# A change to a kernel

A Trainium2 kernel in raw Bass. Each change is traced through the code before it is run; then its result is given, and at the end why.

## The inputs

From the reference program:

~~~python
kernel_name = 'mk_seq_preln_d4_jaxref_r8_07a5ff'
~~~

The reference program's inputs, by name, type and shape:

~~~text
L0_attn_x: float32 [16, 256, 128]
L0_attn_Wqkv: float32 [384, 128]
L0_attn_Wproj: float32 [128, 128]
L0_attn_bproj: float32 [128]
L0_ffn_w_gate: int32 [384, 128]
L0_ffn_w_up: int32 [384, 128]
L0_ffn_w_down: int32 [128, 384]
L1_attn_Wqkv: float32 [128, 384]
L1_attn_bqkv: float32 [384]
L1_attn_Wout: float32 [128, 128]
L1_attn_bout: float32 [128]
L1_ffn_router_w: float32 [16, 128]
L1_ffn_correction_bias: float32 [16]
L1_ffn_gate_w: float32 [16, 128, 32]
L1_ffn_up_w: float32 [16, 128, 32]
L1_ffn_down_w: float32 [16, 32, 128]
L1_ffn_shared_gate_w: float32 [256, 128]
L1_ffn_shared_up_w: float32 [256, 128]
L1_ffn_shared_down_w: float32 [128, 256]
L2_attn_in_proj_w: float32 [128, 128]
L2_attn_conv_w: float32 [128, 1, 4]
L2_attn_conv_b: float32 [128]
L2_attn_W_q: float32 [128, 128]
L2_attn_W_k: float32 [128, 128]
L2_attn_W_v: float32 [128, 128]
L2_attn_W_alpha: float32 [128, 128]
L2_attn_b_alpha: float32 [128]
L2_attn_W_beta: float32 [128, 128]
L2_attn_b_beta: float32 [128]
L2_attn_out_proj_w: float32 [128, 128]
L2_ffn_W1: float32 [512, 128]
L2_ffn_b1: float32 [512]
L2_ffn_W2: float32 [128, 512]
L2_ffn_b2: float32 [128]
L3_attn_Wr: float32 [128, 2]
L3_attn_br: float32 [2]
L3_attn_step_bias: float32 [3]
L3_attn_ln1_g: float32 [128]
L3_attn_ln1_b: float32 [128]
L3_attn_ln2_g: float32 [128]
L3_attn_ln2_b: float32 [128]
L3_attn_ls1: float32 [128]
L3_attn_ls2: float32 [128]
L3_attn_Wqkv: float32 [128, 384]
L3_attn_Wout: float32 [128, 128]
L3_attn_Wgate: float32 [128, 128]
L3_attn_Win_ssm: float32 [128, 256]
L3_attn_conv_w: float32 [128, 1, 4]
L3_attn_conv_b: float32 [128]
L3_attn_Wout_ssm: float32 [128, 128]
L3_attn_Wg: float32 [128, 8]
L3_attn_W1: float32 [8, 128, 256]
L3_attn_W2: float32 [8, 256, 128]
L3_attn_W3: float32 [8, 128, 256]
L3_ffn_router_kernel_DE: float32 [128, 8]
L3_ffn_kernel_gating_EDF: float32 [8, 128, 256]
L3_ffn_kernel_up_EDF: float32 [8, 128, 256]
L3_ffn_kernel_down_EFD: float32 [8, 256, 128]
~~~

## The kernel

This version passes the check below. Parts that the changes do not touch are left out, as marked.

~~~python
from contextlib import ExitStack
import numpy as np
import concourse.bass as bass
from concourse import mybir
F32 = mybir.dt.float32
F32R = mybir.dt.float32r
BF16 = mybir.dt.bfloat16
I32 = mybir.dt.int32
ALU = mybir.AluOpType
ACT = mybir.ActivationFunctionType
AX = mybir.AxisListType
P = 128
BATCH, T, C = 16, 256, 128
# ... lines 14 to 16 left out
H, HD = 16, 8
# ... lines 18 to 39 left out
        self.sem, self.per, self.base = sem, per, base
    def at(self, it, k=None):
        return self.base + it * self.per + (self.per if k is None else k)
# ... lines 43 to 59 left out
        self.ps = ctx.enter_context(nc.psum_tensor("ps", [P, 8, 512], F32))
        self.X = self.sb("X", [P, TILES, C])
        self.XT = self.sb("XT", [P, TILES * P])
# ... lines 63 to 70 left out
        at = 4096
# ... lines 72 to 86 left out
        self.logits = self.sb("logits", [P, TILES, 16])
# ... lines 88 to 94 left out
    def sb(self, name, shape, dt=F32):
# ... lines 96 to 109 left out
        at, views = 0, {}
# ... lines 111 to 116 left out
        out, at = [], 0
# ... lines 118 to 145 left out
class Norm:
    def __init__(self, k, tiles, bank, router=None, tail_t=None, scale=None, shift=None, src=None):
        self.k, self.J, self.bank, self.router, self.tail_t = k, tiles, bank, router, tail_t
# ... lines 149 to 164 left out
    def normalise(self, dve, it):
        k = self.k
        dve.wait_ge(self.e["rstd_ready"].sem, self.e["rstd_ready"].at(it))
        if begun(it):
            dve.wait_ge(self.e["turned"].sem, self.e["turned"].at(it - 1))
# ... lines 170 to 183 left out
    def pool_keep(self, pool, it):
        k = self.k
        pool.wait_ge(self.e["xt_ready"].sem, self.e["xt_ready"].at(it))
        k.step(pool)
        pool.tensor_copy(k.XT[:, bass.ts(it, self.J * P)], self.tail_t).then_inc(self.e["kept"].sem, 1)
# ... lines 189 to 192 left out
    def pe(self, pe, it):
        k = self.k
        pe.wait_ge(self.e["xn_ready"].sem, self.e["xn_ready"].at(it))
        if begun(it):
            pe.wait_ge(self.e["xt_ready"].sem, self.e["xt_ready"].at(it - 1))
        for j in range(self.J):
            ins = pe.transpose(k.ps[:, self.bank, j * P:(j + 1) * P], k.xn[:, j, :], k.w["const"]["ident"])
        ins.then_inc(self.e["turned"].sem, 1)
    def pe_route(self, pe, it):
        k = self.k
        pe.wait_ge(self.e["xt_ready"].sem, self.e["xt_ready"].at(it))
        if begun(it):
            pe.wait_ge(self.e["logits_read"].sem, self.e["logits_read"].at(it - 1))
        n = self.router.shape[1]
        for j in range(self.J):
            ins = pe.matmul(k.ps[:, self.bank, j * n:(j + 1) * n], self.tail_t[:, j * P:(j + 1) * P], self.router,
                            start=True, stop=True)
        ins.then_inc(self.e["logits_ready"].sem, 1)
    def act(self, act, it):
        k = self.k
        act.wait_ge(self.e["turned"].sem, self.e["turned"].at(it))
        src = k.ps[:, self.bank, 0:self.J * P]
        if self.router is not None:
            if begun(it):
                act.wait_ge(self.e["kept"].sem, self.e["kept"].at(it - 1))
            if begun(it):
                act.wait_ge(self.e["logits_ready"].sem, self.e["logits_ready"].at(it - 1))
# ... lines 220 to 222 left out
        if self.scale is None:
            act.activation(dst, src, ACT.Copy).then_inc(self.e["xt_ready"].sem, 1)
        else:
            act.activation(dst, src, ACT.Identity, bias=self.shift, scale=self.scale).then_inc(self.e["xt_ready"].sem, 1)
    def act_route(self, act, it):
        k = self.k
        n = self.router.shape[1]
        act.wait_ge(self.e["logits_ready"].sem, self.e["logits_ready"].at(it))
        for j in range(self.J):
            ins = act.activation(k.logits[:, it * self.J + j, 0:n], k.ps[:, self.bank, j * n:(j + 1) * n], ACT.Copy)
        ins.then_inc(self.e["logits_read"].sem, 1)
def phase_setup(k):
    nc = k.nc
    ln = Norm(k, 4, 0)
    def sp(sp):
        for name in ("const", "l0"):
            sp.dma_start(k.wload[name], k.dram[name]).then_inc(k.arrive[name], 16)
        sp.dma_start(k.X[:, :, :], k.dram["x"]).then_inc(k.arrive["x"], 16)
# ... lines 241 to 265 left out
def phase_linear_attention(k):
    nc, ps, w, cst = k.nc, k.ps, k.w["l0"], k.w["const"]
    e = k.signals(NBLK, xs_ready=1, q_ready=1, kv_ready=1, neg_ready=2, exp_ready=2, phi_ready=1, v_ready=1,
                  prod_ready=1, bd_ready=1, out_ready=1, norm_ready=1, proj_ready=1, proj_read=1)
    ln = Norm(k, 4, 7)
# ... lines 271 to 277 left out
    def pool(pool):
        pool.memset(vb[:, :, 128:129], 1.0)
        def body(it, late):
# ... lines 281 to 283 left out
            pool.tensor_copy(xs, k.XT[:, bass.ts(it, BLK)]).then_inc(e["xs_ready"].sem, 1)
            late()
        over_late(pool, NBLK, body, lambda it: ln.pool(pool, it))
    def pe(pe):
        pe.wait_ge(k.arrive["l0"], 16)
        def body(it, late):
            if begun(it):
                pe.wait_ge(e["phi_ready"].sem, e["phi_ready"].at(it - 1))
            pe.matmul(ps[:, 0, :], w["wq"], k.XT[:, bass.ts(it, BLK)], start=True, stop=True).then_inc(e["q_ready"].sem, 1)
# ... lines 293 to 299 left out
            pe.wait_ge(e["v_ready"].sem, e["v_ready"].at(it))
# ... lines 301 to 307 left out
        def late(it, stage):
# ... lines 309 to 316 left out
            if stage == 1:
                pe.wait_ge(e["norm_ready"].sem, e["norm_ready"].at(it))
                if begun(it):
                    pe.wait_ge(e["proj_read"].sem, e["proj_read"].at(it - 1))
# ... lines 321 to 326 left out
    def act(act):
        def body(it, late):
# ... lines 329 to 335 left out
            act.activation(vb[:, :, 0:128].rearrange("p (b t) c -> p b t c", b=2), kpart(128),
                           ACT.Copy).then_inc(e["v_ready"].sem, 1)
            late()
        over_late(act, NBLK, body, lambda it: ln.act(act, it))
    def dve(dve):
# ... lines 341 to 363 left out
        def late(it, stage):
# ... lines 365 to 373 left out
            if stage == 1:
                dve.wait_ge(e["proj_ready"].sem, e["proj_ready"].at(it))
                dve.tensor_tensor(tmp, ps[:, 6, :].rearrange("p (j c) -> p j c", c=P),
                                  w["bproj"].rearrange("p (a c) -> p a c", a=1).broadcast_to([P, 4, P]),
                                  ALU.add).then_inc(e["proj_read"].sem, 1)
# ... lines 379 to 387 left out
def phase_ffn(k, w, chunks, per_y, func=ACT.Silu, b1=None, comb_t=None, routed=0, comb=None, finish=None, ln=None,
              pre=None, store=None):
    nc, ps = k.nc, k.ps
# ... lines 391 to 397 left out
    read, normed, turned, routes = (1, 4, 6, 8) if outs > 1 else (-1, 1, 2, 4)
# ... lines 399 to 454 left out
    def act(act):
# ... lines 456 to 480 left out
        def late(it, stage):
            if ln and stage == 0:
                ln.act(act, it)
            if ln and stage == 1 and ln.router is not None:
                ln.act_route(act, it)
# ... lines 486 to 546 left out
def row4(ap, n=4):
    return ap.rearrange("p (a c) -> p a c", a=1).broadcast_to([P, n, ap.shape[1]])
def pick_first_max(dve, v, code, work, picked):
    top, eq = work
    n, m = v.shape[1], v.shape[2]
    dve.tensor_reduce(top[:, 0:n], v, AX.X, ALU.max)
# ... lines 553 to 557 left out
    dve.tensor_reduce(top[:, n:2 * n], eq, AX.X, ALU.max)
# ... lines 559 to 565 left out
def spread_last(ap, m):
    return ap.rearrange("p (n a) -> p n a", a=1).broadcast_to([P, ap.shape[1], m])
def phase_route_groups(k, comb_t):
    nc, ps, cst, w = k.nc, k.ps, k.w["const"], k.w["l1f"]
    e = k.signals(1, bounded=1, score_exp=1, combined=1)
    t = k.signals(NBLK, staged=1, comb_turned=1, comb_kept=1)
    expn, score, sb, eq, picked, sel, top, gs, g1, g2, geq, stage = k.carve(
        (32, 16), (32, 16), (32, 16), (32, 16), (32, 16), (32, 16), (256,), (32, 4), (32, 4), (32, 4), (32, 4), (4, 16))
    def act(act):
        act.wait_ge(e["bounded"].sem, e["bounded"].at(0))
        act.activation(expn, expn, ACT.Exp, scale=-1.0).then_inc(e["score_exp"].sem, 1)
        def body(it):
            act.wait_ge(t["comb_turned"].sem, t["comb_turned"].at(it))
            act.activation(comb_t[0:16, bass.ts(it, BLK)], ps[0:16, 0, :], ACT.Copy).then_inc(t["comb_kept"].sem, 1)
        over(act, NBLK, body)
    def pe(pe):
        pe.wait_ge(e["combined"].sem, e["combined"].at(0))
        def body(it):
# ... lines 584 to 586 left out
            for j in range(4):
                ins = pe.transpose(ps[0:16, 0, j * P:(j + 1) * P], stage[:, j, :], cst["ident"])
# ... lines 589 to 598 left out
    def dve(dve):
        dve.wait_ge(k.arrive["l1f"], 16)
        dve.tensor_scalar(expn, k.logits[:, :, :], EXP_MIN, None, ALU.max).then_inc(e["bounded"].sem, 1)
# ... lines 602 to 609 left out
        dve.tensor_copy(sel, sb)
        dve.tensor_reduce(gs.rearrange("p n g -> p (n g)"), four(sb), AX.X, ALU.max)
        dve.drain()
        pick_first_max(dve, four(sel), cst["code4"], (top, four(eq)), four(picked))
        dve.tensor_reduce(g1.rearrange("p n g -> p (n g)"), four(sel), AX.X, ALU.max)
# ... lines 615 to 617 left out
        pick_first_max(dve, gs, cst["code4"], (top, geq), g1)
        pick_first_max(dve, gs, cst["code4"], (top, geq), g2)
# ... lines 620 to 624 left out
        dve.memset(sel, 0.0)
        dve.drain()
        for _ in range(4):
            pick_first_max(dve, sb, cst["code16"], (top, eq), picked)
            dve.tensor_tensor(sel, sel, picked, ALU.add)
            dve.drain()
        dve.tensor_tensor(sel, sel, score, ALU.mult)
        dve.drain()
        dve.tensor_reduce(top[:, 0:TILES], sel, AX.X, ALU.add)
# ... lines 634 to 638 left out
        dve.tensor_tensor(k.combine[:, :, :], sel, spread_last(top[:, TILES:2 * TILES], 16),
                          ALU.mult).then_inc(e["combined"].sem, 1)
    k.add_phase(pe=pe, act=act, dve=dve, pool=pool)
def phase_route_two(k, renormalise):
    cst = k.w["const"]
    e = k.signals(1, shifted=1, prob_exp=1)
    v, p, eq, picked, sel, top, pair = k.carve((32, 8), (32, 8), (32, 8), (32, 8), (32, 8), (128,), (2, 32))
    code8 = cst["code16"][:, 8:16]
# ... lines 647 to 654 left out
    def dve(dve):
        dve.tensor_reduce(top[:, 0:TILES], k.logits[:, :, 0:8], AX.X, ALU.max)
        dve.drain()
        dve.tensor_tensor(v, k.logits[:, :, 0:8], spread_last(top[:, 0:TILES], 8),
                          ALU.subtract).then_inc(e["shifted"].sem, 1)
        dve.wait_ge(e["prob_exp"].sem, e["prob_exp"].at(0))
        dve.tensor_reduce(top[:, 0:TILES], v, AX.X, ALU.add)
# ... lines 662 to 667 left out
        if soft:
            dve.tensor_reduce(pair[:, 0, :], p, AX.X, ALU.max)
        dve.drain()
        pick_first_max(dve, v, code8, (top, eq), sel)
        if soft:
            dve.tensor_reduce(pair[:, 1, :], v, AX.X, ALU.max)
# ... lines 674 to 676 left out
        if soft:
# ... lines 678 to 684 left out
            dve.tensor_tensor(sel, sel, spread_last(pair[:, 1, :], 8), ALU.mult)
            dve.tensor_tensor(picked, picked, spread_last(pair[:, 0, :], 8), ALU.mult)
            dve.drain()
            dve.tensor_tensor(k.combine[:, :, 0:8], sel, picked, ALU.add)
        else:
            dve.tensor_tensor(sel, sel, picked, ALU.add)
            dve.drain()
            dve.tensor_tensor(sel, sel, p, ALU.mult)
            dve.drain()
            dve.tensor_reduce(top[:, 0:TILES], sel, AX.X, ALU.add)
# ... lines 695 to 699 left out
            dve.tensor_tensor(k.combine[:, :, 0:8], sel, spread_last(top[:, TILES:2 * TILES], 8), ALU.mult)
# ... lines 701 to 707 left out
def phase_attention(k, name, w, biased, causal, finish, ln):
    nc, ps, cst = k.nc, k.ps, k.w["const"]
    e = k.signals(BATCH, qk_ready=1, qk_high=2, qk_split=2, nat_ready=8, max_ready=8, comb_ready=2, mt_turned=2,
                  mt_kept=2, st_ready=8, prob_ready=8, pv_done=4, v_ready=1, v_kept=1, o_kept=1, o_turned=1,
                  heads_ready=1, heads_turned=1, heads_kept=1, proj_ready=1, proj_read=1)
    spread = k.signals(BATCH // 2, qk_even_front=128, qk_even_back=128, qk_odd_front=128, qk_odd_back=128)
    prep = k.signals(1, bias_here=512, wout_here=256)
    PT, on, oT, tmp = k.carve((2, 4, 512), (2, 128), (256,), (2, 128), base=k.scr)
    Vp, ob = k.carve((2, 8, 96), (512,), base=k.scr2[:, 6144:8704])
    wqk, wo, rd = k.carve((2, 128), (128,), (4, 8), base=k.scr2[:, 8960:9728])
    nf, bqk = k.carve((2, 2, 8), (2,), base=k.small[:, 0:64])
    vh = Vp.rearrange("p b a (h c) -> p b a h c", h=2)
    qa, ka, split, mt, comb, sel = k.carve((2, 4, 256), (2, 4, 256), (2, 4, 256), (2, 256), (2, 2, 4, 32), (2, 2, 128),
                                           base=k.scr_r)
    i100, mnat = k.mpack[:, 0:128], k.mpack[:, 128:640]
    steps = [(b, s) for b in range(-2, BATCH + 1) for s in range(8)]
    def has(c):
        return 0 <= c < BATCH
    def here(c, half):
        return spread["qk_" + ("even", "odd")[c % 2] + ("_front", "_back")[half]]
# ... lines 728 to 731 left out
    def sp(sp):
        sp.wait_ge(k.arrive[name], 16)
        for n, src in enumerate(("bq", "bk")):
            for r in range(4):
                for g in range(4):
                    at = 64 * (g // 2) + 16 * r + g % 2
                    if biased:
# ... lines 739 to 743 left out
        for c in range(BATCH):
            for half in range(2):
                if half == 0:
                    sp.wait_ge(e["qk_split"].sem, e["qk_split"].at(c))
                if has(c - 2):
                    sp.wait_ge(e["st_ready"].sem, e["st_ready"].at(c - 2, 4 * half + 4))
                sig = here(c, half)
                for n, dst, parts in ((0, qa, (0, 0, 1, 1)), (1, ka, (2, 3, 2, 3))):
                    for slot in range(4):
                        sp.dma_start(dst[slot:P:4, c % 2, 2 * half:2 * half + 2, :].bitcast(F32),
                                     split[64 * half:64 * half + 64, c % 2, parts[slot], :].bitcast(F32)).then_inc(sig.sem, 16)
    def pool(pool):
        pool.wait_ge(k.arrive[name], 16)
        pool.memset(Vp, 0.0)
# ... lines 758 to 761 left out
        for n, src in enumerate(("wq", "wk")):
            four = w[src].rearrange("p (r h g s d) -> p h r d g s", r=4, h=2, g=2, s=4)
            for half in range(2):
                pool.tensor_scalar(wqk[:, n, 64 * half:64 * half + 64].rearrange("p (r d g) -> p r d g", r=4, g=2),
                                   four[:, half, :, :, :, 0], float(HD) ** -0.5 if n == 0 else 1.0, None, ALU.mult)
        pool.drain()
        for par in range(2):
            for at in (0, 32):
                pool.memset(vh[:, par, :, :, at + HD:at + 2 * HD], 1.0)
        if biased:
            pool.wait_ge(prep["bias_here"].sem, prep["bias_here"].at(0))
            pool.tensor_scalar(bqk[:, 0:1], bqk[:, 0:1], float(HD) ** -0.5, None, ALU.mult)
# ... lines 774 to 776 left out
        def combined(c, half):
            pool.wait_ge(e["max_ready"].sem, e["max_ready"].at(c, 4 * half + 4))
            if has(c - 1):
                pool.wait_ge(e["mt_turned"].sem, e["mt_turned"].at(c - 1, half + 1))
            k.step(pool)
            four = nf[:, half].rearrange("p q (a c) -> p q a c", a=1).broadcast_to([P, 2, 4, 8])
            pool.tensor_copy(comb[:, half, :, :, 0:8], four)
            pool.drain()
            pool.tensor_tensor(comb[:, half, :, :, 8:16], four, comb[:, half, :, :, 0:8].bitcast(F32),
                               ALU.subtract).then_inc(e["comb_ready"].sem, 1)
        for b in range(-1, BATCH + 1):
            if has(b):
                combined(b, 1)
            if has(b - 1):
                ln.pool_rstd(pool, b - 1)
            if has(b + 1):
                combined(b + 1, 0)
            if has(b - 1):
                ln.pool_keep(pool, b - 1)
    def pe(pe):
        pe.wait_ge(k.ready[name], 1)
        pe.wait_ge(k.ready[name + "_sel"], 1)
        pe.wait_ge(prep["wout_here"].sem, prep["wout_here"].at(0))
        pe.wait_ge(k.arrive["mask"], 16)
        pe.wait_ge(k.arrive["l1f"], 16)
        def turned_scores(b, s, turn):
            g, x, half, par = s // 2, s % 2, s // 4, b % 2
            pair = (2 * x, 2 * x + 1)
# ... lines 805 to 832 stand in the diff
            g, x, par = p // 2, p % 2, c % 2
            if turn == 0:
# ... lines 835 to 881 stand in the diff
        def project(c):
            if has(c - 2):
# ... lines 884 to 891 stand in the diff
            ins.then_inc(e["qk_ready"].sem, 1)
        def turn_maxima(c, half):
            pe.wait_ge(e["comb_ready"].sem, e["comb_ready"].at(c, half + 1))
            if half:
# ... lines 896 to 905 stand in the diff
            ins.then_inc(e["mt_turned"].sem, 1)
        def project_out(c):
            pe.wait_ge(e["heads_kept"].sem, e["heads_kept"].at(c))
            for t in range(2):
# ... lines 910 to 928 stand in the diff
                if has(b):
# ... lines 930 to 959 stand in the diff
            g, x = s // 2, s % 2
            act.wait_ge(e["st_ready"].sem, e["st_ready"].at(b, s + 1))
            if g >= 2:
# ... lines 963 to 969 stand in the diff
            if has(c - 2):
                act.wait_ge(here(c, 0).sem, here(c, 0).at(c // 2 - 1))
                act.wait_ge(here(c, 1).sem, here(c, 1).at(c // 2 - 1))
            for n in range(2):
                act.activation(split[:, c % 2, 2 * n, :], ps[:, 7, n * 256:n * 256 + 256], ACT.Identity,
# ... lines 975 to 980 stand in the diff
        def keep_values(c):
            act.wait_ge(e["v_ready"].sem, e["v_ready"].at(c))
            if has(c - 2):
# ... lines 984 to 990 stand in the diff
            if has(c - 1):
                act.wait_ge(e["o_turned"].sem, e["o_turned"].at(c - 1))
            act.activation(ob, ps[:, 6, :], ACT.Copy).then_inc(e["o_kept"].sem, 1)
        def keep_heads(c):
            act.wait_ge(e["heads_turned"].sem, e["heads_turned"].at(c))
# ... lines 996 to 1021 stand in the diff
        code = tmp[:, 0, 0:8]
        for gm in range(2):
            dve.tensor_reduce(code[:, 2 * gm:2 * gm + 1], rows_of(4 * gm), AX.X, ALU.add)
            dve.tensor_reduce(code[:, 2 * gm + 1:2 * gm + 2], rows_of(4 * gm + 8), AX.X, ALU.add)
        dve.tensor_reduce(code[:, 4:5], cst["ident"][:, 16:128:32], AX.X, ALU.add)
        dve.drain()
        for gm in range(2):
            dve.tensor_tensor(code[:, 5 + gm:6 + gm], code[:, 2 * gm:2 * gm + 1], code[:, 2 * gm + 1:2 * gm + 2], ALU.add)
        dve.drain()
        for gm in range(2):
            dve.tensor_copy(sel[:, gm, 0, :], code[:, 5 + gm:6 + gm].broadcast_to([P, P]))
            dve.tensor_scalar(sel[:, gm, 1, :], code[:, 5 + gm:6 + gm].broadcast_to([P, P]), code[:, 4:5], None, ALU.add)
        dve.drain().then_inc(k.ready[name + "_sel"], 1)
        dve.wait_ge(k.ready[name], 1)
        def maxima(c, p):
            half, at = p // 4, 4 * ((p // 2) % 2) + 2 * (p % 2)
            dve.wait_ge(e["nat_ready"].sem, e["nat_ready"].at(c, p + 1))
# ... lines 1039 to 1045 stand in the diff
                dve.wait_ge(here(c, 0).sem, here(c, 0).at(c // 2 - 1))
                dve.wait_ge(here(c, 1).sem, here(c, 1).at(c // 2 - 1))
            dve.wait_ge(e["qk_high"].sem, e["qk_high"].at(c))
            for n in range(2):
                dve.scalar_tensor_tensor(split[:, c % 2, 2 * n + 1, :], ps[:, 7, n * 256:n * 256 + 256], bqk[:, n:n + 1],
                                         split[:, c % 2, 2 * n, :].bitcast(F32), ALU.add,
                                         ALU.subtract).then_inc(e["qk_split"].sem, 1)
        def normalised(c):
# ... lines 1054 to 1060 stand in the diff
                ins = dve.tensor_tensor(on.rearrange("p t (a m d) -> p m t a d", m=2, d=HD)[:, m],
                                        turned[:, 2 * m:2 * m + 2, :, 0, :],
                                        rd[:, 2 * m:2 * m + 2, :].rearrange("p t (a u) -> p t a u", u=1).broadcast_to(
                                            [P, 2, 8, HD]), ALU.mult)
            ins.then_inc(e["heads_ready"].sem, 1)
        for b, s in steps:
            if has(nat_of(b, s)[0]):
# ... lines 1068 to 1076 stand in the diff
            if s == 6 and has(b - 1):
                ln.normalise(dve, b - 1)
    k.add_phase(pool=pool, pe=pe, act=act, dve=dve, sp=sp)
def conv_taps(dve, c, x, cw, cb):
    dve.tensor_scalar(c, x, cw[:, 3:4], cb, ALU.mult, ALU.add)
    for n in range(1, 4):
        dve.drain()
        dve.scalar_tensor_tensor(c[:, :, n:T], x[:, :, 0:T - n], cw[:, 3 - n:4 - n], c[:, :, n:T], ALU.mult, ALU.add)
    dve.drain()
def two(ap):
    return ap.rearrange("p (s t) -> p s t", s=2)
def phase_delta_inputs(k, qkv, alpha, beta):
    nc, ps, w = k.nc, k.ps, k.w["l2a"]
    e = k.signals(NBLK, xp_ready=1, conv_ready=1, conv_gate=1, xc_ready=1, five_ready=1, gates_ready=1,
                  gates_kept=1, squares=1, norms_ready=1, inverse_norms=1, five_read=1)
    c, sg, xc, gz, sq, n2, rn, ab = k.carve(
        (512,), (512,), (512,), (2, 4, 128), (4, 256), (4, 4), (4, 4), (16,))
    def pe(pe):
        pe.wait_ge(k.arrive["l2a"], 16)
        def body(it, late):
            if begun(it):
                pe.wait_ge(e["conv_ready"].sem, e["conv_ready"].at(it - 1))
            pe.matmul(ps[:, 0, :], w["win"], k.XT[:, bass.ts(it, BLK)], start=True,
# ... lines 1100 to 1128 left out
    def dve(dve):
# ... lines 1130 to 1138 left out
        def late(it):
# ... lines 1140 to 1143 left out
            dve.tensor_reduce(n2.rearrange("p a b -> p (a b)"), sq.rearrange("p a (b d) -> p (a b) d", d=64), AX.X, ALU.add)
# ... lines 1145 to 1147 left out
            dve.tensor_reduce(ab, gz.rearrange("p a j (h d) -> p (a j h) d", d=64), AX.X, ALU.add)
# ... lines 1149 to 1168 left out
def phase_decays(k, alpha, la, gam):
    ps, cst = k.ps, k.w["const"]
# ... lines 1171 to 1178 left out
    def pe(pe):
        pe.wait_ge(e["logs"].sem, e["logs"].at(0))
        flat = la.rearrange("p t h -> p (t h)")
        pe.matmul(ps[:, 0, 0:64], cst["upinc"], flat, start=True, stop=True)
        pe.matmul(ps[:, 0, 64:128], cst["gt"], flat, start=True, stop=True).then_inc(e["log_sums"].sem, 1)
    k.add_phase(dve=dve, act=act, pe=pe)
def phase_delta_rule(k, qkv, beta, la, gam):
    nc, ps, cst, w = k.nc, k.ps, k.w["const"], k.w["l2a"]
    LV = 7
    e = k.signals(NBLK, copied=1, values_copied=1, carried_kept=1, qk_turned=1, qk_kept=1, gt_ready=1, ratio_sum=1, ratio_exp=1, ratio_ready=1,
                  tri_ready=1, lx_ready=2 * LV, lx_masked=2 * LV, upd_ready=2 * LV, x_grown=2 * LV, u0_ready=1,
                  u0_kept=1, s_ready=1, s_kept=1, carry_ready=1, rhs_ready=1, u1_ready=1, u1_kept=1, o_ready=1,
                  o_kept=1, o_turned=1, oT_kept=1, proj_ready=1, proj_read=1)
    ln = Norm(k, 4, 7)
    nat, kqT, ratio = k.carve((4, 4, 128), (4, 3, 128), (8, 128))
    s2 = k.scr2
    at = [0]
    def more(*shape):
        n = int(np.prod(shape))
        v = s2[:, at[0]:at[0] + n]
        at[0] += n
        names = "abcd"[:len(shape)]
        if len(shape) == 1:
            return v
        return v.rearrange("p (" + " ".join(names) + ") -> p " + " ".join(names), **dict(zip(names[1:], shape[1:])))
# ... lines 1204 to 1206 left out
    U, S, R, QS, O, oT, kqc = more(4, 128), more(2, 128), more(2, 128), more(2, 128), more(4, 128), more(512,), more(2, 2, 128)
    bv = nat[:, :, 3, :]
    wkt = more(4, 128)
    assert at[0] <= s2.shape[1], at
# ... lines 1211 to 1214 left out
    def pool(pool):
        def body(it, late):
# ... lines 1217 to 1224 left out
            for j in range(4):
# ... lines 1226 to 1228 left out
                for h in range(2):
                    ins = pool.tensor_tensor(slg[:, unit(j, h), :], cst["gt"],
# ... lines 1231 to 1233 left out
            pool.tensor_tensor(ratio, ratio, row4(cst["upinc"], 8), ALU.mult).then_inc(e["ratio_ready"].sem, 1)
# ... lines 1235 to 1251 left out
    def pe(pe):
        def body(it, late):
            pe.wait_ge(e["copied"].sem, e["copied"].at(it))
            for t in range(4):
                for n in range(3):
                    ins = pe.transpose(ps[:, t, n * P:(n + 1) * P], nat[:, t, n, :], cst["ident"])
            ins.then_inc(e["qk_turned"].sem, 1)
            late(0)
            for t in range(4):
                for h in range(2):
                    ins = pe.matmul(ps[:, 4 + h, t * P:(t + 1) * P], slg[:, unit(t, h), :], cst["upinc"],
# ... lines 1263 to 1274 left out
            for l in range(LV):
                for hf in range(2):
                    if l:
                        pe.wait_ge(e["x_grown"].sem, e["x_grown"].at(it, 2 * (l - 1) + hf + 1))
                    for n in range(4):
                        un = 4 * hf + n
                        rhs = Xm[:, un, :] if l else cst["ident"]
                        ins = pe.matmul(ps[:, 3 * hf, n * P:(n + 1) * P], tri[:, un, 0, :], rhs, start=True, stop=True)
                    ins.then_inc(e["lx_ready"].sem, 1)
                for hf in range(2):
                    pe.wait_ge(e["lx_masked"].sem, e["lx_masked"].at(it, 2 * l + hf + 1))
                    for n in range(4):
# ... lines 1287 to 1290 left out
                        ins = pe.matmul(ps[:, 3 * hf + 2, n * P:(n + 1) * P], T1[:, un, :],
                                        XTm[:, un, :] if l else cst["ident"], start=True, stop=True)
# ... lines 1293 to 1298 left out
        def late(it, stage):
            if stage == 0:
                pe.wait_ge(e["values_copied"].sem, e["values_copied"].at(it))
                if begun(it):
                    pe.wait_ge(e["proj_read"].sem, e["proj_read"].at(it - 1))
                for b in range(2):
                    for h in range(2):
                        ins = pe.matmul(ps[:, 6, b * P + 64 * h:b * P + 64 * h + 64], XTm[:, unit(2 * b, h), :],
                                        bv[:, 2 * b, hs(h)], start=True, stop=True)
                ins.then_inc(e["u0_ready"].sem, 1)
            if stage == 1:
                if begun(it):
                    pe.wait_ge(ln.e["xt_ready"].sem, ln.e["xt_ready"].at(it - 1))
# ... lines 1312 to 1315 left out
            if stage == 2:
# ... lines 1317 to 1335 left out
                pe.wait_ge(e["o_kept"].sem, e["o_kept"].at(it))
                for t in range(4):
                    ins = pe.transpose(ps[:, 7, t * P:(t + 1) * P], O[:, t, :], cst["ident"])
                ins.then_inc(e["o_turned"].sem, 1)
# ... lines 1340 to 1347 left out
    def act(act):
        def body(it, late):
# ... lines 1350 to 1354 left out
            act.activation(kqT.rearrange("p t n c -> p t (n c)"), ps[:, 0:4, 0:384], ACT.Copy).then_inc(e["qk_kept"].sem, 1)
# ... lines 1356 to 1362 left out
        def late(it, stage):
            if stage == 0:
                act.wait_ge(e["u0_ready"].sem, e["u0_ready"].at(it))
                act.activation(U.rearrange("p (b c) d -> p c b d", c=2)[:, 0], tiles4(ps[:, 6, 0:256]),
                               ACT.Copy).then_inc(e["u0_kept"].sem, 1)
            if stage == 1:
                act.wait_ge(e["u1_ready"].sem, e["u1_ready"].at(it))
                act.activation(U.rearrange("p (b c) d -> p c b d", c=2)[:, 1], tiles4(ps[:, 7, 0:256]),
                               ACT.Copy).then_inc(e["u1_kept"].sem, 1)
                act.wait_ge(e["o_turned"].sem, e["o_turned"].at(it))
                act.activation(oT, ps[:, 7, :], ACT.Copy).then_inc(e["oT_kept"].sem, 1)
                ln.act(act, it)
        over_staged(act, NBLK, body, late, 2)
    def dve(dve):
        def body(it, late):
# ... lines 1378 to 1388 left out
            for l in range(LV):
                mask = cst["lvl"][:, l * P:(l + 1) * P]
# ... lines 1391 to 1396 left out
                for hf in range(2):
                    us = slice(4 * hf, 4 * hf + 4)
                    dve.wait_ge(e["upd_ready"].sem, e["upd_ready"].at(it, 2 * l + hf + 1))
                    if l == 0:
                        dve.tensor_tensor(Xm[:, us, :], row4(cst["ident"]), T1[:, us, :], ALU.subtract)
                        ins = dve.tensor_tensor(XTm[:, us, :], row4(cst["ident"]), tiles4(ps[:, 3 * hf + 2, :]), ALU.subtract)
# ... lines 1403 to 1412 left out
        def late(it, stage):
            if stage == 0:
                dve.wait_ge(e["s_ready"].sem, e["s_ready"].at(it))
                dve.tensor_tensor(S, tiles4(ps[:, 7, 0:256]), row4(cst["bd64"], 2), ALU.mult).then_inc(e["s_kept"].sem, 1)
# ... lines 1417 to 1424 left out
                dve.tensor_tensor(R, bv.rearrange("p (b c) d -> p c b d", c=2)[:, 1], R, ALU.subtract).then_inc(e["rhs_ready"].sem, 1)
# ... lines 1426 to 1430 left out
                dve.drain().then_inc(e["o_kept"].sem, 1)
            if stage == 1:
# ... lines 1433 to 1435 left out
                dve.drain().then_inc(e["proj_read"].sem, 1)
# ... lines 1437 to 1441 left out
def phase_ternary(k, names):
    ps, cst, w = k.ps, k.w["const"], k.w["l2f"]
# ... lines 1444 to 1473 left out
def phase_mix_inputs(k, xp, ssm, gate, wsum, rest):
    nc, ps, w, cst = k.nc, k.ps, k.w["l3a"], k.w["const"]
# ... lines 1476 to 1479 left out
    def pool(pool):
        def body(it):
# ... lines 1482 to 1484 left out
            pool.tensor_copy(xs, k.XT[:, bass.ts(it, BLK)]).then_inc(e["xs_ready"].sem, 1)
# ... lines 1486 to 1563 left out
def eight_layers(nc, dram):
    with ExitStack() as ctx:
        k = Kernel(nc, ctx, dram)
        region = lambda at, n: k.region[:, at:at + n * TILES].rearrange("p (t c) -> p t c", t=TILES)
        X = k.X
# ... lines 1569 to 1584 left out
        def add_attention(dve, it, y, tmp, e):
            dve.tensor_tensor(tmp, y, row4(k.w["l1a"]["bout"], 2), ALU.add).then_inc(e["proj_read"].sem, 1)
# ... lines 1587 to 1590 left out
        tail_t = k.scr2[:, 8704:8960]
# ... lines 1592 to 1614 left out
        def blend(dve, it, y, tmp, e):
            tl = bass.ts(it, 2)
            dve.tensor_tensor(tmp, y, gate[:, tl, :], ALU.mult).then_inc(e["proj_read"].sem, 1)
# ... lines 1618 to 1653 left out
        def store(e):
            def sp(sp):
                def body(it):
                    sp.wait_ge(e["rows_done"].sem, e["rows_done"].at(it))
                    sp.dma_start(dram["out"][:, bass.ts(it, 4), :], X[:, bass.ts(it, 4), :]).then_inc(k.stored, 16)
# ... lines 1659 to 1681 left out
    ln = Norm(k, 4, 7, scale=w["g1"], shift=w["be1"], src=lambda t: xp[:, t, :])
# ... lines 1683 to 1747 left out
def layout(x):
# ... lines 1749 to 1754 left out
    w["l1a"] = dict(wq=heads_four(qkv[:, 0:128]), wk=heads_four(qkv[:, 128:256]), wv=qkv[:, 256:384],
                    wout=heads_halves(g("L1_attn_Wout")), bq=heads_four_bias(b[0:128]), bk=heads_four_bias(b[128:256]),
                    bv=rows(b[256:384]), bout=rows(g("L1_attn_bout")))
# ... lines 1758 to 1802 left out
~~~

## The check

Each version is built for the chip and then run in the instruction-level simulator with its race detector on. The run must end, and the outputs must be finite and agree with the reference within bounds. A version can fail by a data race, a semaphore race, a deadlock, NaN or inf, wrong values, a read of memory that it has not written, or a refusal by the build. The simulator fills memory that was never written with NaN and refuses most reads of bytes that still belong to an earlier tile.

## Change 1, to the kernel above

~~~diff
--- before.py
+++ after.py
@@ -805,28 +805,28 @@
             if turn == 0:
                 if s % 4 == 0:
                     pe.wait_ge(e["mt_kept"].sem, e["mt_kept"].at(b, half + 1))
-                if s >= 2:
-                    pe.wait_ge(e["prob_ready"].sem, e["prob_ready"].at(b, s - 1))
+                if s:
+                    pe.wait_ge(e["prob_ready"].sem, e["prob_ready"].at(b, s))
                 elif has(b - 1):
-                    pe.wait_ge(e["prob_ready"].sem, e["prob_ready"].at(b - 1, s + 7))
+                    pe.wait_ge(e["prob_ready"].sem, e["prob_ready"].at(b - 1))
             if turn in (1, 2):
                 kt = turn - 1
                 for r in pair:
                     t = slice(32 * r, 32 * r + 32)
-                    pe.matmul(ps[:, 2 + r, kt * 256:kt * 256 + 256], ka[t, par, g, kt * P:kt * P + P], qa[t, par, g, :],
+                    pe.matmul(ps[:, 4 + r % 2, kt * 256:kt * 256 + 256], ka[t, par, g, kt * P:kt * P + P], qa[t, par, g, :],
                               start=(kt == 0), stop=False, skip_group_check=True)
             if turn == 3:
                 for kt in range(2):
                     for r in pair:
                         t = slice(32 * r, 32 * r + 32)
-                        ins = pe.matmul(ps[:, 2 + r, kt * 256:kt * 256 + 256], sel[t, g % 2, kt, :], mt[t, half, :],
+                        ins = pe.matmul(ps[:, 4 + r % 2, kt * 256:kt * 256 + 256], sel[t, g % 2, kt, :], mt[t, half, :],
                                         start=False, stop=not causal, skip_group_check=True)
                 if not causal:
                     ins.then_inc(e["st_ready"].sem, 1)
             if turn == 4 and causal:
                 for r in pair:
                     for kt in range(2):
-                        ins = pe.matmul(ps[:, 2 + r, kt * 384:kt * 384 + P], mnat[:, 0:P], i100,
+                        ins = pe.matmul(ps[:, 4 + r % 2, kt * 384:kt * 384 + P], mnat[:, 0:P], i100,
                                         start=False, stop=True, skip_group_check=True)
                 ins.then_inc(e["st_ready"].sem, 1)
         def scores(c, p, turn):
@@ -835,47 +835,49 @@
                 if p % 4 == 0:
                     sig = here(c, p // 4)
                     pe.wait_ge(sig.sem, sig.at(c // 2))
-                if p:
-                    pe.wait_ge(e["max_ready"].sem, e["max_ready"].at(c, p))
+                if p >= 2:
+                    pe.wait_ge(e["max_ready"].sem, e["max_ready"].at(c, p - 1))
                 elif has(c - 1):
-                    pe.wait_ge(e["max_ready"].sem, e["max_ready"].at(c - 1))
+                    pe.wait_ge(e["max_ready"].sem, e["max_ready"].at(c - 1, p + 7))
             if turn in (1, 2):
                 qt = turn - 1
                 for a in range(2):
                     t = slice(32 * (2 * x + a), 32 * (2 * x + a) + 32)
-                    ins = pe.matmul(ps[:, a, qt * 256:qt * 256 + 256], qa[t, par, g, qt * P:qt * P + P], ka[t, par, g, :],
+                    ins = pe.matmul(ps[:, 2 * x + a, qt * 256:qt * 256 + 256], qa[t, par, g, qt * P:qt * P + P], ka[t, par, g, :],
                                     start=(qt == 0), stop=not causal, skip_group_check=True)
                 if turn == 2 and not causal:
                     ins.then_inc(e["nat_ready"].sem, 1)
             if turn == 4 and causal:
                 for a in range(2):
-                    pe.matmul(ps[:, a, 0:256], i100, mnat[:, 0:256], start=False, stop=True, skip_group_check=True)
-                    ins = pe.matmul(ps[:, a, 384:512], i100, mnat[:, 384:512], start=False, stop=True, skip_group_check=True)
+                    pe.matmul(ps[:, 2 * x + a, 0:256], i100, mnat[:, 0:256], start=False, stop=True, skip_group_check=True)
+                    ins = pe.matmul(ps[:, 2 * x + a, 384:512], i100, mnat[:, 384:512], start=False, stop=True,
+                                    skip_group_check=True)
                 ins.then_inc(e["nat_ready"].sem, 1)
-        def values(c, g):
-            pe.wait_ge(e["prob_ready"].sem, e["prob_ready"].at(c, 2 * g + 2))
-            if g == 0:
-                pe.wait_ge(e["v_kept"].sem, e["v_kept"].at(c))
-                if has(c - 1):
-                    pe.wait_ge(e["heads_ready"].sem, e["heads_ready"].at(c - 1))
+        def values(c, g, kt):
+            if kt == 0:
+                pe.wait_ge(e["prob_ready"].sem, e["prob_ready"].at(c, 2 * g + 2))
+                if g == 0:
+                    pe.wait_ge(e["v_kept"].sem, e["v_kept"].at(c))
+                    if has(c - 1):
+                        pe.wait_ge(e["o_kept"].sem, e["o_kept"].at(c - 1))
             at, col = at_window(g), 256 * (g % 2)
-            for kt in range(2):
-                for r in range(4):
-                    ins = pe.matmul(ps[32 * r:32 * r + 32, 6, col:col + 256], Vp[:, c % 2, 4 * kt + r, at:at + 32],
-                                    PT[:, g % 2, r, kt * 256:kt * 256 + 256], start=(g == 0 and kt == 0),
-                                    stop=(g >= 2 and kt == 1), tile_position=(0, 32 * r), skip_group_check=True)
-            ins.then_inc(e["pv_done"].sem, 1)
+            for r in range(4):
+                ins = pe.matmul(ps[32 * r:32 * r + 32, 6, col:col + 256], Vp[:, c % 2, 4 * kt + r, at:at + 32],
+                                PT[:, g % 2, r, kt * 256:kt * 256 + 256], start=(g == 0 and kt == 0),
+                                stop=(g >= 2 and kt == 1), tile_position=(0, 32 * r), skip_group_check=True)
+            if kt:
+                ins.then_inc(e["pv_done"].sem, 1)
         def turn_values(c):
             pe.wait_ge(e["o_kept"].sem, e["o_kept"].at(c))
-            for n in range(4):
-                ins = pe.transpose(ps[:, 6, n * P:(n + 1) * P], ob[:, n * P:(n + 1) * P], cst["ident"])
-            ins.then_inc(e["o_turned"].sem, 1)
-        def turn_heads(c):
-            pe.wait_ge(e["heads_ready"].sem, e["heads_ready"].at(c))
             if has(c + 1):
                 pe.wait_ge(e["mt_kept"].sem, e["mt_kept"].at(c + 1, 2))
             if has(c - 1):
                 pe.wait_ge(ln.e["logits_read"].sem, ln.e["logits_read"].at(c - 1))
+            for n in range(4):
+                ins = pe.transpose(ps[:, 7, n * P:(n + 1) * P], ob[:, n * P:(n + 1) * P], cst["ident"])
+            ins.then_inc(e["o_turned"].sem, 1)
+        def turn_heads(c):
+            pe.wait_ge(e["heads_ready"].sem, e["heads_ready"].at(c))
             for t in range(2):
                 ins = pe.transpose(ps[:, 7, t * P:(t + 1) * P], on[:, t, :], cst["ident"])
             ins.then_inc(e["heads_turned"].sem, 1)
@@ -884,8 +886,10 @@
                 pe.wait_ge(e["mt_kept"].sem, e["mt_kept"].at(c - 2, 1))
             if has(c - 1):
                 pe.wait_ge(e["qk_split"].sem, e["qk_split"].at(c - 1))
+            if has(c - 2):
+                pe.wait_ge(e["v_kept"].sem, e["v_kept"].at(c - 2))
             if has(c - 4):
-                pe.wait_ge(ln.e["logits_read"].sem, ln.e["logits_read"].at(c - 4))
+                pe.wait_ge(ln.e["xt_ready"].sem, ln.e["xt_ready"].at(c - 4))
             x = k.XT[:, c * 256:c * 256 + 256]
             for n in range(2):
                 ins = pe.matmul(ps[:, 7, n * 256:n * 256 + 256], wqk[:, n, :], x, start=True, stop=True)
@@ -896,10 +900,17 @@
                 if has(c + 2):
                     pe.wait_ge(e["qk_split"].sem, e["qk_split"].at(c + 2))
                 if has(c - 2):
-                    pe.wait_ge(ln.e["logits_read"].sem, ln.e["logits_read"].at(c - 2))
-                pe.wait_ge(e["mt_kept"].sem, e["mt_kept"].at(c, 1))
+                    pe.wait_ge(ln.e["xt_ready"].sem, ln.e["xt_ready"].at(c - 2))
+                pe.wait_ge(e["v_kept"].sem, e["v_kept"].at(c))
             else:
-                pe.wait_ge(e["v_kept"].sem, e["v_kept"].at(c))
+                if has(c - 2):
+                    pe.wait_ge(e["proj_read"].sem, e["proj_read"].at(c - 2))
+                if has(c - 1):
+                    pe.wait_ge(e["mt_kept"].sem, e["mt_kept"].at(c - 1, 2))
+                if has(c - 3):
+                    pe.wait_ge(ln.e["logits_read"].sem, ln.e["logits_read"].at(c - 3))
+                if has(c + 1):
+                    pe.wait_ge(e["qk_split"].sem, e["qk_split"].at(c + 1))
             for qt in range(2):
                 ins = pe.transpose(ps[:, 7, qt * P:qt * P + P],
                                    comb[:, half, qt].rearrange("p a c -> p (a c)").bitcast(F32), cst["ident"])
@@ -910,19 +921,21 @@
                 ins = pe.matmul(ps[:, 7, t * P:(t + 1) * P], oT[:, t * P:(t + 1) * P], wo, start=True, stop=True)
             ins.then_inc(e["proj_ready"].sem, 1)
         def project_values(c):
-            if has(c - 2):
-                pe.wait_ge(e["proj_read"].sem, e["proj_read"].at(c - 2))
+            for t in range(2):
+                out = ps[:, 7, 256 + t * P:256 + (t + 1) * P]
+                ins = pe.matmul(out, k.XT[:, c * 256 + t * P:c * 256 + t * P + P], w["wv"], start=True, stop=not biased)
+                if biased:
+                    ins = pe.matmul(out, cst["upinc"][0:1, :], w["bv"][0:1, :], start=False, stop=True)
+            ins.then_inc(e["v_ready"].sem, 1)
+        def route(c):
+            pe.wait_ge(ln.e["xt_ready"].sem, ln.e["xt_ready"].at(c))
             if has(c - 1):
-                pe.wait_ge(e["mt_kept"].sem, e["mt_kept"].at(c - 1, 2))
-            if has(c + 1):
-                pe.wait_ge(e["qk_split"].sem, e["qk_split"].at(c + 1))
-            for t in range(2):
-                ins = pe.matmul(ps[:, 7, t * P:(t + 1) * P], k.XT[:, c * 256 + t * P:c * 256 + t * P + P], w["wv"],
-                                start=True, stop=not biased)
-                if biased:
-                    ins = pe.matmul(ps[:, 7, t * P:(t + 1) * P], cst["upinc"][0:1, :], w["bv"][0:1, :], start=False,
-                                    stop=True)
-            ins.then_inc(e["v_ready"].sem, 1)
+                pe.wait_ge(ln.e["logits_read"].sem, ln.e["logits_read"].at(c - 1))
+            n = ln.router.shape[1]
+            for j in range(2):
+                ins = pe.matmul(ps[:, 7, 256 + j * n:256 + (j + 1) * n], ln.tail_t[:, j * P:(j + 1) * P], ln.router,
+                                start=True, stop=True)
+            ins.then_inc(ln.e["logits_ready"].sem, 1)
         for b, s in steps:
             c, p = nat_of(b, s)
             for turn in range(5):
@@ -930,30 +943,29 @@
                     turned_scores(b, s, turn)
                 if has(c):
                     scores(c, p, turn)
-            if s == 0 and has(b - 2):
-                ln.pe_route(pe, b - 2)
             if s == 1 and has(b + 2):
                 project(b + 2)
             if s == 2 and has(b):
                 turn_maxima(b, 1)
-            if s == 2 and has(b - 1):
+            if s == 2 and has(b - 2):
+                route(b - 2)
+            if s == 3 and has(b - 1):
                 turn_values(b - 1)
-            if s == 3 and has(b - 1):
+            if s == 4 and has(b - 1):
                 turn_heads(b - 1)
-            if s == 4 and has(b - 1):
+            if s == 5 and has(b - 1):
                 project_out(b - 1)
-            if s == 5 and has(b + 1):
-                project_values(b + 1)
             if s == 6 and has(b + 1):
                 turn_maxima(b + 1, 0)
+                project_values(b + 1)
             if s == 7 and has(b - 1):
                 if has(b + 1):
-                    pe.wait_ge(e["mt_kept"].sem, e["mt_kept"].at(b + 1, 1))
+                    pe.wait_ge(e["v_kept"].sem, e["v_kept"].at(b + 1))
                 pe.wait_ge(e["proj_read"].sem, e["proj_read"].at(b - 1))
                 ln.pe(pe, b - 1)
-            if s % 2 and has(b if s > 1 else b - 1):
-                values(*((b, s // 2 - 1) if s > 1 else (b - 1, 3)))
-        ln.pe_route(pe, BATCH - 1)
+            if has(b if s > 1 else b - 1):
+                values(*((b, s // 2 - 1, s % 2) if s > 1 else (b - 1, 3, s)))
+        route(BATCH - 1)
     def act(act):
         act.wait_ge(k.ready[name], 1)
         def exponentials(b, s):
@@ -963,7 +975,7 @@
                 act.wait_ge(e["pv_done"].sem, e["pv_done"].at(b, g - 1))
             elif has(b - 1):
                 act.wait_ge(e["pv_done"].sem, e["pv_done"].at(b - 1, g + 3))
-            act.activation(PT[:, g % 2, 2 * x:2 * x + 2, :], ps[:, 2 + 2 * x:4 + 2 * x, :],
+            act.activation(PT[:, g % 2, 2 * x:2 * x + 2, :], ps[:, 4:6, :],
                            ACT.Exp).then_inc(e["prob_ready"].sem, 1)
         def high(c):
             act.wait_ge(e["qk_ready"].sem, e["qk_ready"].at(c))
@@ -975,6 +987,10 @@
                                bias=bqk[:, n:n + 1]).then_inc(e["qk_high"].sem, 1)
         def keep_maxima(c, half):
             act.wait_ge(e["mt_turned"].sem, e["mt_turned"].at(c, half + 1))
+            if half == 0:
+                act.wait_ge(e["v_ready"].sem, e["v_ready"].at(c))
+            elif has(c - 2):
+                act.wait_ge(ln.e["logits_ready"].sem, ln.e["logits_ready"].at(c - 2))
             if has(c - 1):
                 act.wait_ge(e["st_ready"].sem, e["st_ready"].at(c - 1, 4 * half + 4))
             act.activation(mt[:, half, :], ps[:, 7, 0:256], ACT.Copy).then_inc(e["mt_kept"].sem, 1)
@@ -984,7 +1000,7 @@
                 act.wait_ge(e["pv_done"].sem, e["pv_done"].at(c - 2))
             for m in range(2):
                 ins = act.activation(vh[:, c % 2, :, m, :].rearrange("p a (n c) -> p a n c", c=16)[:, :, 0:3:2, 0:HD],
-                                     ps[:, 7, 0:256].rearrange("p (a n m d) -> p m a n d", n=2, m=2, d=HD)[:, m], ACT.Copy)
+                                     ps[:, 7, 256:512].rearrange("p (a n m d) -> p m a n d", n=2, m=2, d=HD)[:, m], ACT.Copy)
             ins.then_inc(e["v_kept"].sem, 1)
         def keep_sums(c):
             act.wait_ge(e["pv_done"].sem, e["pv_done"].at(c))
@@ -996,26 +1012,30 @@
             if has(c - 1):
                 act.wait_ge(e["proj_ready"].sem, e["proj_ready"].at(c - 1))
             act.activation(oT, ps[:, 7, 0:256], ACT.Copy).then_inc(e["heads_kept"].sem, 1)
+        def keep_logits(c):
+            act.wait_ge(ln.e["logits_ready"].sem, ln.e["logits_ready"].at(c))
+            n = ln.router.shape[1]
+            act.activation(k.logits[:, 2 * c:2 * c + 2, 0:n], ps[:, 7, 256:256 + 2 * n].rearrange("p (j n) -> p j n", n=n),
+                           ACT.Copy).then_inc(ln.e["logits_read"].sem, 1)
         for b, s in steps:
             if has(b):
                 exponentials(b, s)
-            if s == 0 and has(b - 2):
-                ln.act_route(act, b - 2)
             if s == 1 and has(b + 2):
                 high(b + 2)
             if s == 1 and has(b - 1):
                 keep_sums(b - 1)
             if s == 2 and has(b):
                 keep_maxima(b, 1)
-            if s == 3 and has(b - 1):
+            if s == 2 and has(b - 2):
+                keep_logits(b - 2)
+            if s == 4 and has(b - 1):
                 keep_heads(b - 1)
-            if s == 5 and has(b + 1):
-                keep_values(b + 1)
             if s == 6 and has(b + 1):
                 keep_maxima(b + 1, 0)
+                keep_values(b + 1)
             if s == 7 and has(b - 1):
                 ln.act(act, b - 1)
-        ln.act_route(act, BATCH - 1)
+        keep_logits(BATCH - 1)
     def dve(dve):
         dve.wait_ge(k.arrive["const"], 16)
         rows_of = lambda at: cst["ident"][:, at:at + 100:33]
@@ -1039,7 +1059,7 @@
             if p % 4 == 0 and has(c - 1):
                 dve.wait_ge(e["comb_ready"].sem, e["comb_ready"].at(c - 1, half + 1))
             dve.tensor_reduce(nf[:, half, :, at:at + 2].rearrange("p q a -> p a q"),
-                              ps[:, 0:2, :].rearrange("p a (q s) -> p a q s", q=2), AX.X, ALU.max,
+                              ps[:, 2 * (p % 2):2 * (p % 2) + 2, :].rearrange("p a (q s) -> p a q s", q=2), AX.X, ALU.max,
                               negate=True).then_inc(e["max_ready"].sem, 1)
         def low(c):
             if has(c - 2):
@@ -1054,7 +1074,7 @@
             dve.wait_ge(e["o_turned"].sem, e["o_turned"].at(c))
             if has(c - 1):
                 dve.wait_ge(e["heads_turned"].sem, e["heads_turned"].at(c - 1))
-            turned = ps[:, 6, :].rearrange("p (n a u d) -> p n a u d", a=8, u=2, d=HD)
+            turned = ps[:, 7, :].rearrange("p (n a u d) -> p n a u d", a=8, u=2, d=HD)
             dve.reciprocal(rd, turned[:, :, :, 1, 0])
             dve.drain()
             for m in range(2):
@@ -1068,9 +1088,9 @@
                 maxima(*nat_of(b, s))
             if s == 1 and has(b + 2):
                 low(b + 2)
-            if s == 2 and has(b - 1):
+            if s == 3 and has(b - 1):
                 normalised(b - 1)
-            if s == 4 and has(b - 1):
+            if s == 5 and has(b - 1):
                 dve.wait_ge(e["proj_ready"].sem, e["proj_ready"].at(b - 1))
                 finish(dve, b - 1, ps[:, 7, 0:256].rearrange("p (t c) -> p t c", c=P), tmp, e)
                 ln.stats(dve, b - 1)
~~~

### Trace

1. Hunks in order.
 - `turned_scores`: outputs move from banks `2 + r` to `4 + r % 2`; the prob_ready wait goes from s-1 to s.
 - `scores`: banks `a` become `2 * x + a`; the max_ready wait loosens by one step.
 - `values`: one kt per call; waits o_kept(c-1) instead of heads_ready(c-1).
 - `turn_values`: bank 6 to bank 7, taking over the mt_kept and logits_read waits of `turn_heads`.
 - `project`, `turn_maxima`, `project_values` (now columns 256:512 of bank 7) and the new `route`: new bank 7 waits.
 - PE schedule: route at s=2, turn_values s=3, turn_heads s=4, project_out s=5, project_values s=6, values at every s.
 - ACT: exponentials read banks 4:6; `keep_maxima` gains waits; `keep_values` reads columns 256:512; new `keep_logits`.
 - DVE: maxima read `2 * (p % 2)`; normalised reads bank 7 at s=3; finish runs at s=5.

2. Natural scores, banks 0-3. For p=0, x=0 gives banks 0,1; for p=1, banks 2,3. DVE reads `2 * (p % 2)`, the same pair. Is the reuse covered? p=2 waits max_ready(c,1), the reader of p=0. p=7 waits 6, the reader of p=5. p=0 of the next c waits `at(c - 1, 7)`, the reader of p=6; p=1 waits 8, the reader of p=7. Each is the last reader of that pair. Row tile 2x+a writes only bank 2x+a, so different row tiles do not share a bank. Closed.

3. Turned scores, banks 4,5. At s=0 r=0,1 goes to banks 4,5; at s=1 r=2,3 reuses them after prob_ready(b,1), exactly exponentials(b,0). For s=0 of the next b, `at(b - 1)` means all 8. Exponentials write PT slots 2x:2x+2 from `ps[:, 4:6, :]`, so r=2x lands in slot 2x. The kt=0 `start` clears the bank's bits, kt=1 overwrites, and turn 3 adds. The Trainium skill's PSUM page says two row tiles must not write one bank at once; r and r+1 differ in bank, and consecutive steps are separated by the wait. Closed.

4. `values` with kt split. At b, s=0,1 run (b-1,3,0/1); s=2,3 run (b,0,0/1); s=6,7 run (b,2,0/1). pv_done rises once per g at kt=1. Could exponentials starve? exp(b,4) needs pv_done(b,1), made at PE s=3. exp(b,2) needs pv_done(b-1,4), made at s=1. exp(b,0) needs pv_done(b-1,3), made at b-1, s=7. PE at s=2 needs only exp(b,1). No cycle.
 Bank 6 is written only here and read only by keep_sums. values(b,0,0) waits o_kept(b-1), its only reader, so dropping heads_ready is right. Start at g=0, kt=0 clears the quadrant's bits; g=1 at column 256 overwrites; g=2,3 add. Bank 7 starts do not touch bank 6. Closed.

5. Bank 7, middle trip b=5. PE order: project(7), turn_maxima(5,1), route(3), turn_values(4), turn_heads(4), project_out(4), turn_maxima(6,0), project_values(6), ln.pe(4). The router Norm's bank is set on a line left out; bank 7 fits the old waits.
 - project(7): the preceding users are project_values(5) and ln.pe(3). Waits v_kept(5) and xt_ready(3) cover them.
 - turn_maxima(5,1): qk_split(7) covers high and low; xt_ready(3) and v_kept(5) are also waited.
 - route(3): does it write beside keep_maxima(5,1) reading columns 0:256? That ACT read waits logits_ready(3), so no bank collision.
 - turn_values(4): mt_kept(5,2) and logits_read(3) cover both ACT reads.
 - turn_heads(4): heads_ready(4) is on DVE's last read of the bank.
 - project_out(4): heads_kept(4).
 - turn_maxima(6,0): proj_read(4), the increment on the read of y.
 - project_values(6): no wait of its own; it follows turn_maxima(6,0), whose waits cover the whole bank. keep_maxima(6,0) waits v_ready(6), so no ACT read beside the write.
 - ln.pe(4): v_kept(6). Does this cover keep_maxima(6,0)'s read? keep_values follows it on ACT; the PSUM page calls ACT strict FIFO. Closed.

6. Does a `start` in project_values or route hurt neighbouring columns? Per that same PSUM page, first_mm clears bits, not data, and turn_maxima's transposes are finished values. The biased pair for t=0 completes before t=1 starts. Closed.

7. First and last trips. b=-1: project(1) waits qk_split(0); turn_maxima(0,0) waits qk_split(1); keep_values(0) has no pv_done to wait for. b=0: project(2) waits mt_kept(0,1), v_kept(0). No route runs before b=2, and keep_maxima's wait has `has(c - 2)`. b=15: no project; turn_maxima(15,1) waits xt_ready(13), the last user's reader. b=16: route(14) waits xt_ready(14); turn_values(15) waits logits_read(14); ln.pe(15) waits proj_read(15); the tail `route(BATCH - 1)` waits xt_ready(15), and keep_logits(15) follows. Counts of logits_ready and logits_read reach 16 each.

8. Deadlock across queues. `nat_of` is left out; turn_maxima(b+1,0) at s=6 and (b,1) at s=2 keep their places, consistent with p=3 at s=4 and p=7 at s=0. DVE s=5: maxima, then finish waits proj_ready(b-1), PE s=5, which waits heads_kept from ACT s=4, after heads_ready from DVE s=3. Pool runs pool_rstd(b-1) before combined(b+1,0): stats now comes at DVE s=5, still ahead of PE s=6's comb_ready wait, and DVE's s=5 work needs nothing from PE s=6. ACT s=2: keep_maxima(b,1) waits logits_ready(b-2), PE s=2, needing xt_ready(b-2) from b-1, s=7 and logits_read(b-3). PE s=3 then needs exp(b,2), ahead of keep_maxima on ACT. DVE s=6 normalise feeds PE s=7. No cycle.

9. Other buffers. tail_t: ln.act(it) waits logits_ready(it-1) and kept(it-1); route(it-1) precedes ln.pe(it) on PE. XT: pool_keep(it) follows xt_ready(it), which follows project_values(it). `ob`: keep_sums waits o_turned(c-1). Vp: keep_values(b+1) waits pv_done(b-1), done at s=1. `mt`: st_ready(c-1) waits remain. keep_values' 256 columns split as 8·2·2·8; keep_logits' 2n columns split as (j n), a legal ACT read of PSUM into SBUF. All closed.

10. No fault is found. The riskiest access is project_values into bank 7 beside keep_maxima's read, closed by `act.wait_ge(e["v_ready"].sem, e["v_ready"].at(c))` and the v_kept wait before ln.pe. The forecast is a pass; the residual risk lies in lines left out.

Verdict before the run: it passes the check (chance of passing: 88 in 100).

### Result

The version passed the check. It also gave the right result on a Trainium2 chip.

## Why change 1 passed

A near version failed with a data race:

~~~text
PsumBankConflict: PSUM bank conflict (core 0): Activation READ(ps) and the earlier PE WRITE(ps) both use PSUM bank 7, partitions 0-31, and nothing orders them: the earlier instruction is PE instruction #433 and engine Activation is only synchronized with PE instructions through #430.
Prior Instruction I-1056 :  PE Matmult out=[dt.float32@ps_set+3968:[[4096, 128], [1, 128]]] in=[dt.float32@region_set+5760:[[12288, 128], [1, 128]], dt.float32@XT_set+128:[[4096, 128], [1, 128]]] start_tensor_calc=True stop_tensor_calc=False tile_size=(128, 128) tile_position=(0, 0) 
[cut]
~~~

From that version to this one:

~~~diff
--- before.py
+++ after.py
@@ -988,4 +988,8 @@
         def keep_maxima(c, half):
             act.wait_ge(e["mt_turned"].sem, e["mt_turned"].at(c, half + 1))
+            if half == 0:
+                act.wait_ge(e["v_ready"].sem, e["v_ready"].at(c))
+            elif has(c - 2):
+                act.wait_ge(ln.e["logits_ready"].sem, ln.e["logits_ready"].at(c - 2))
             if has(c - 1):
                 act.wait_ge(e["st_ready"].sem, e["st_ready"].at(c - 1, 4 * half + 4))
~~~

The tightest place is bank 7 at `s == 6`. PE runs `turn_maxima(b + 1, 0)` into columns 0:256, then `project_values(b + 1)` into columns 256:512 with no wait of its own. `mt_turned` therefore orders ACT's `ps[:, 7, 0:256]` read only after the transposes, while the value matmuls may still be writing the bank. The added `act.wait_ge(e["v_ready"].sem, e["v_ready"].at(c))` puts the read after the last of them. For half 1 the wait on `logits_ready` of c - 2 does the same against `route(b - 2)`.

The near version lacks exactly these four lines. Its message fits `project_values(0)`, t = 1: bank 7 starts at 7 · 512 = 3584, and 3584 + 256 + 128 = 3968; the operand `XT_set+128` agrees. ACT was synchronised only through #430, the writer is #433. The message does not print the reader's line; `keep_maxima(0, 0)` is likely.

The deciding rule is the PSUM page's: two engines on one bank and quadrant collide even at disjoint columns. The message applies the same rule. The waits close no cycle, since PE reaches `project_values` straight after the transposes and `route` needs only earlier reads. The passing version also gave the right result on the chip; the near version on a chip is not run.

The trace in hindsight. Step 5 decided it: it found that `project_values` has no wait of its own and that `keep_maxima(6,0)` waits `v_ready(6)`, and for half 1 that the read waits `logits_ready(3)`. Those are the four lines the near version lacks. No step that carries the verdict is false. Step 1 is wrong on one point: it lists `project_values` under new bank 7 waits, whereas the diff takes its three waits away and puts them in `turn_maxima`, as step 5 then says. Step 5 took the router Norm's bank from a line left out, and step 8 took the order given by `nat_of` from left-out lines; the pass shows no deadlock in the simulator, which settles step 8's doubt for this build.

To carry over. When a change lets one engine fill a second column range of a PSUM bank while another engine reads the first, check that the reader waits for the last write to the bank in that quadrant, not only for the write that made its own columns, or that the later write waits for the reader.
